# A change to a kernel

A Trainium2 kernel in raw Bass. Each change is traced through the code before it is run; then its result is given, and at the end why.

## The inputs

From the reference program:

~~~python
kernel_name = 'mk_flamingo_gated_d2_seqx_r4_414dc5'
~~~

The reference program's inputs, by name, type and shape:

~~~text
x: float32 [8, 112, 256]
ctx_768: float32 [8, 375, 192]
g_xattn: float32 [2]
g_ffn: float32 [2]
L0_xattn_Wq: float32 [256, 256]
L0_xattn_bq: float32 [256]
L0_xattn_Wk: float32 [192, 256]
L0_xattn_bk: float32 [256]
L0_xattn_Wv: float32 [192, 256]
L0_xattn_bv: float32 [256]
L0_xattn_Wo: float32 [256, 256]
L0_xattn_bo: float32 [256]
L0_ffn_ln_gamma: float32 [256]
L0_ffn_ln_beta: float32 [256]
L0_ffn_abel_w: float32 [256, 256]
L0_ffn_abel_b: float32 [256]
L0_ffn_moe_gate_w: float32 [256, 8]
L0_ffn_moe_gate_b: float32 [8]
L0_ffn_ew1: float32 [8, 256, 512]
L0_ffn_eb1: float32 [8, 512]
L0_ffn_ew2: float32 [8, 512, 256]
L0_ffn_eb2: float32 [8, 256]
L0_ffn_gens: float32 [3, 256, 256]
L0_ffn_gc_w: float32 [512, 1]
L0_ffn_gc_b: float32 [1]
L1_xattn_Wq: float32 [256, 1024]
L1_xattn_Wk: float32 [192, 1024]
L1_xattn_Wv: float32 [192, 1024]
L1_xattn_Wo: float32 [1024, 256]
L1_xattn_bo: float32 [256]
L1_xattn_q_down: float32 [256, 32]
L1_xattn_q_up: float32 [32, 1024]
L1_xattn_q_alpha: float32 [1]
L1_xattn_k_down: float32 [192, 32]
L1_xattn_k_up: float32 [32, 1024]
L1_xattn_k_alpha: float32 [1]
L1_xattn_v_down: float32 [192, 32]
L1_xattn_v_up: float32 [32, 1024]
L1_xattn_v_alpha: float32 [1]
L1_xattn_o_down: float32 [1024, 32]
L1_xattn_o_up: float32 [32, 256]
L1_xattn_o_alpha: float32 [1]
L1_xattn_Wk_ipa: float32 [192, 1024]
L1_xattn_Wv_ipa: float32 [192, 1024]
L1_ffn_Wg_s: float32 [512, 256]
L1_ffn_Wu_s: float32 [512, 256]
L1_ffn_Wd_s: float32 [256, 512]
L1_ffn_Wg: float32 [8, 512, 256]
L1_ffn_Wu: float32 [8, 512, 256]
L1_ffn_Wd: float32 [8, 256, 512]
L1_ffn_Wr: float32 [8, 256]
L1_ffn_rb: float32 [8]
~~~

## The kernel

This version passes the check below. Parts that the changes do not touch are left out, as marked.

~~~python
from contextlib import ExitStack
import concourse.bass as bass
from concourse import mybir
F32 = mybir.dt.float32
F16 = mybir.dt.float16
U32 = mybir.dt.uint32
ALU = mybir.AluOpType
ACT = mybir.ActivationFunctionType
AX = mybir.AxisListType
B, S, C = 8, 112, 256
KV, CKV = 375, 192
H = 16
# ... lines 13 to 20 left out
WS = 64.0
CLAMP = 10000.0
EPS = 1e-5
IPA = 4
# ... lines 25 to 27 left out
OS = 16.0
NP = H // 2
SQ, DEG = 2, 8
# ... lines 31 to 40 left out
NORM_LAG = 2
# ... lines 42 to 45 left out
NT = (2 * T - E) // SLOTS + E
STEPS = B + NT
PIECE = 512
PIECES = 6
PIECES0 = 4
CUTS0 = E * PIECES0
# ... lines 52 to 57 stand in the diff
class Layer:
    def __init__(self, index, dim):
        self.index, self.dim = index, dim
        self.width = H * dim
# ... lines 62 to 75 left out
        if index == 0:
            at = {0: 1, 1: 3, 2: 5, 3: 7, 4: 9, 5: 11}
            out_at = {0: 5, 1: 13}
        else:
            at = dict(enumerate((1, 1, 2, 3, 3, 4, 5, 6, 7, 7, 8, 12, 13, 13, 14, 15, 15)))
# ... lines 81 to 99 left out
def build(nc, a, out):
    ctx = ExitStack()
    with ctx:
# ... lines 103 to 106 left out
        X = sb("X", [S, B, C])
        Y = sb("Y", [S, B, C])
# ... lines 109 to 112 left out
        ST = sb("ST", [128, 2, STAGE_N])
# ... lines 114 to 118 left out
        KT = sb("KT", [128, 12288], F16)
        V = sb("V", [128, 2, 2, NCH, 1024], F16)
# ... lines 121 to 130 left out
        qflat = qz[:, :, :, :, :].rearrange("p a q h n -> p (a q h n)")
# ... lines 132 to 139 left out
        tg = sb("tg", [S, 4])
# ... lines 141 to 153 left out
        gam = sb("gam", [S, 4, C])
# ... lines 155 to 162 left out
        SP2 = ctx.enter_context(nc.psum_tensor("sp", [128, 2, 512], F32))
        TP2 = ctx.enter_context(nc.psum_tensor("tp", [128, 2, 512], F32))
        pb = [SP2[:, 0, :], SP2[:, 1, :], TP2[:, 0, :], TP2[:, 1, :]] + \
             [ctx.enter_context(nc.psum_tensor(f"pb{i}", [128, 512], F32))[:, :] for i in range(4, 8)]
        SB_, TB_, OBK, GB = pb[0:2], pb[2:4], pb[4:6], pb[6:8]
# ... lines 168 to 173 left out
        kT = [[KT[:, (2 * p + q) * 3000:(2 * p + q + 1) * 3000].rearrange("p (t k) -> p t k", t=8)
               for q in range(2)] for p in range(2)]
        VF = V[:, :, :, :, :].rearrange("p a b c d -> p (a b c d)")
        AB = VF[0:S, 7168:7168 + 2 * B * C].bitcast(F32).rearrange("p (b c) -> p b c", b=B)
# ... lines 178 to 184 stand in the diff
        cut_in = ZF[:, 0:2 * PIECE].rearrange("p (a n) -> p a n", a=2)
        cut_out = ZF[:, 2 * PIECE:4 * PIECE].bitcast(F16).rearrange("p (a q n) -> p a q n", a=2, q=2)
        zeros = W1[:, 0, 0:2 * C].bitcast(F32)
        W1F = W1[:, :, :].rearrange("p q n -> p (q n)")
        cF = cT[:, :, :, :].rearrange("p q k n -> p (q k n)")
        BLK = E * PIECE
        EARLY = [(cF, 0, 0, 2), (W1F[:, 0:BLK], 0, 2, 1), (W1F[:, 2 * BLK:3 * BLK], 0, 3, 1)]
        LATE = [(W1F[:, BLK:2 * BLK], 0, 4, 1), (W1F[:, 3 * BLK:4 * BLK], 0, 5, 1), (KT, 1, 0, 3), (VF, 1, 3, 3)]
# ... lines 193 to 196 left out
        HOMES0 = [(W1F, 0, 0, 4), (KT, 1, 0, 3), (VF, 1, 3, 1)]
# ... lines 198 to 202 left out
        ST1, at = ST[:, 1, :], 0
# ... lines 204 to 228 left out
        earlier = rs(112, E * E).rearrange("p (e f) -> p e f", e=E)
# ... lines 230 to 290 left out
        def context(k, g):
            c0, c1 = g * 4 * KV, (g + 1) * 4 * KV
# ... lines 293 to 315 left out
        LORA_CHUNKS = len(lora_parts)
        chunks1 = []
        for j, (c0, w, dst) in enumerate(lora_parts):
# ... lines 319 to 326 left out
        chunks = chunks0 + chunks1
        F0 = len(chunks0)
        def staged(n, c0, w):
            if F0 <= n < F0 + LORA_CHUNKS:
                home = (merge_at[0], merge_at[1], ZF[:, 1024:2048])[(n - F0) % 3]
                return home[0:chunks[n][0], c0:c0 + w]
            if n < F0:
                home = flat if n < NE else W1F.bitcast(F32)[:, C:]
                o = sum(chunk[1] for chunk in (early[:n] if n < NE else late[:n - NE]))
                return home[0:chunks[n][0], o + c0:o + c0 + w]
            o = (n - F0 - LORA_CHUNKS + 1) * 2048
            return flat[0:chunks[n][0], o + c0:o + c0 + w]
        def chunks_sync(sp, first, last):
            for n in range(first, last):
                if n >= F0 + STAGES:
                    sp.wait_ge(s["chunk_lo"], n - STAGES + 1)
                elif n >= F0:
                    sp.wait_ge(s["chunk_lo"], F0)
                sp.dma_start(staged(n, 0, chunks[n][1]), chunks[n][2]).then_inc(landing(n)[0], 16)
# ... lines 346 to 349 left out
        def chunk_arrived(eng, n):
            eng.wait_ge(*landing(n))
        NAMES = "qkvo"
        def factor_pairs(p):
            name, c0 = NAMES[p // 4], p % 4 * 512
# ... lines 355 to 366 left out
        def merge_product(pe, p):
            if p == 0:
                pe.wait_ge(s["chunk_lo"], F0 + LORA_CHUNKS)
# ... lines 370 to 384 left out
        def merge_hi(act, h):
# ... lines 386 to 388 left out
            act.activation(merge_cut[h % 2][0], merge_at[h % 2], ACT.Copy, scale=WS).then_inc(s["merge_hi"], 1)
# ... lines 390 to 419 left out
        def cut_hi(act, n):
            rows, cols, src, hi, lo, lora = chunks[n]
            chunk_arrived(act, n)
            act.activation(hi, staged(n, 0, cols), ACT.Copy,
                           scale=WS if n not in plain else 1.0).then_inc(s["chunk_hi"], 1)
        def lo_pieces(n):
            rows, cols, src, hi, lo, lora = chunks[n]
            return lo if isinstance(lo, list) else [(slice(0, rows), 0, cols, lo)]
        def cut_lo(dve, n, j):
            part, c0, w, dst = lo_pieces(n)[j]
            if j == 0:
                dve.wait_ge(s["chunk_hi"], n + 1)
            x = dve.scalar_tensor_tensor(dst, staged(n, c0, w)[part], WS if n not in plain else 1.0,
                                         chunks[n][3][part, c0:c0 + w], ALU.mult, ALU.subtract)
            if j == len(lo_pieces(n)) - 1:
                x.then_inc(s["chunk_lo"], 1)
# ... lines 436 to 443 left out
        NC0, NC1 = len(chunks0), len(chunks)
        FREE_NORM, EDGE_NORM = {0: 0, 3: 2}, (1, 3)
        SMALL0, SQRT0, TURN0 = (0, 6, 20, 26), (0, 1, 3, 4), (0, 4, 9, 13, 17)
        def norm_vector(dve, r, src, dst):
# ... lines 448 to 457 left out
            dve.tensor_scalar(lnc[:, 0, 0, :], mv[:, :, 1], EPS, None, ALU.add).then_inc(sm_, 1)
            reciprocal_root(dve, SMALL0[use] + 1, SQRT0[use] + 1, 1, slice(0, B))
            for b in range(B):
                dve.tensor_scalar(dst[:, b, :], src[:, b, :], mv[:, b, 0:1], lnc[:, 6, 0, b:b + 1],
                                  ALU.subtract, ALU.mult).then_inc(nn_, 1)
        def reciprocal_root(dve, small, root, sets, batches):
# ... lines 464 to 472 left out
            dve.tensor_scalar(of[5], of[4], -0.5, 1.5, ALU.mult, ALU.add).then_inc(sm_, 1)
# ... lines 474 to 485 left out
        def edge_stats(dve, l, b):
# ... lines 487 to 489 left out
            dve.bn_stats(stats[:, b, :], X[:, b, :]).then_inc(s["ln_stats"], 1)
            dve.wait_ge(s["ln_stats"], B * use + b + 1)
            dve.bn_aggr(mv[:, b, :], stats[:, b, :]).then_inc(s["ln_aggr"], 1)
        def edge_args(dve, l, part):
            batches = EDGE_PARTS[part]
            dve.wait_ge(s["ln_aggr"], B * EDGE_NORM[l] + batches.stop)
            dve.tensor_scalar(lnc[:, 0, 0, batches], mv[:, batches, 1], EPS, None, ALU.add).then_inc(s["ln_small"], 1)
# ... lines 497 to 515 left out
        def edge_once(dve, first, last, done):
            for b in range(first, last):
                dve.tensor_scalar(Y[:, b, :], X[:, b, :], mv[:, b, 0:1], lnc[:, 6, 0, b:b + 1], ALU.subtract, ALU.mult)\
                   .then_inc(done, 1)
# ... lines 520 to 537 left out
        def edge_turn_scalar(act, l, n):
            i, src, hi, _ = edge_turn_at(l, n)
            act.wait_ge(s["ln_tmm"], i + 1)
            act.activation(hi, src, ACT.Copy).then_inc(s["ln_thi"], 1)
        def edge_turn_vector(dve, l, n):
            i, src, hi, lo = edge_turn_at(l, n)
            dve.wait_ge(s["ln_thi"], i + 1)
            dve.scalar_tensor_tensor(lo, src, 1.0, hi, ALU.mult, ALU.subtract).then_inc(s["ln_tlo"], 1)
# ... lines 546 to 613 left out
        def front_done(L, bv, bs, which):
            F, U, _, _ = counts(L)
# ... lines 616 to 626 left out
        def context_products(w, j, cols, tokens):
            if w is WKV0:
                at = [w[:, n, j * C:(j + 1) * C][:, cols] for n in range(4)]
            else:
                first, second = (w[:, q, j * 2048:(j + 1) * 2048] for q in range(2))
                at = [first[:, 0:1024][:, cols], first[:, 1024:2048][:, cols], first[:, 1024:2048][:, cols],
# ... lines 633 to 635 left out
        def attention_tensor(pe, L):
# ... lines 637 to 644 left out
            def unit(kind, u, n, ns, bv, bs, behind=1):
# ... lines 646 to 672 left out
                elif u[0] == "i":
                    pe.wait_ge(g_free, front_done(L, bv, bs, "q"))
                    for h in range(H):
                        dst = bank[0:S, h * 2 * IPA:(h + 1) * 2 * IPA].rearrange("p (q j) -> p q j", q=2)
# ... lines 677 to 679 left out
                elif u[0] == "t":
                    if u[1] == 0:
                        pe.wait_ge(s[f"o_rd{l}"], (bv + 1) * L.groups)
                    for j in range(L.qt):
                        c0 = (u[1] * 4 + j) * 128
# ... lines 685 to 747 left out
            def batch(where, bv, bs):
                todo = unit_numbers(L, where, bv, bs)
                at = {u: ns for _, kind, u, n, ns, _ in todo if kind == "out"}
# ... lines 751 to 799 left out
        def attention_scalar(act, L):
            l = L.index
            g_mm, g_hi = s[f"g_mm{l}"], s[f"g_hi{l}"]
            def unit(kind, u, n, ns, bv, bs):
# ... lines 804 to 816 left out
                elif u[0] == "k":
                    act.activation(kT[bs % 2][0][:, u[1], 0:L.keys], bank[:, 0:L.keys], ACT.Copy,
                                   scale=1.0 / WS).then_inc(g_hi, 1)
# ... lines 820 to 823 left out
                else:
                    g = u[1]
                    act.activation(OT[:, 0, g * L.qt:(g + 1) * L.qt, :],
                                   bank[:, 0:L.qt * S].rearrange("p (t n) -> p t n", t=L.qt), ACT.Copy,
                                   scale=OS if l else 1.0)\
# ... lines 829 to 891 left out
        def attention_vector(dve, L):
# ... lines 893 to 895 left out
            F, U, _, _ = counts(L)
            EARLIER, ALL = 2 * F + (B - 2) * U, 2 * F + (B - 2) * U + 2 * len(L.out)
            TAIL = ALL - len(L.out)
            def unit(kind, u, n, ns, nh, bv, bs):
# ... lines 900 to 934 left out
                else:
# ... lines 936 to 938 left out
                    dve.tensor_reduce(sc, bank[0:S, 0:H * 2 * IPA].rearrange("p (h q j) -> p h j q", h=H, q=2),
                                      AX.X, ALU.add).then_inc(s["ipa_sc1"], 1)
                    dve.wait_ge(s["ipa_sc1"], bv + 1)
                    dve.tensor_reduce(si[:, 0, :], sc, AX.X, ALU.max).then_inc(s["ipa_m1"], 1)
                    dve.wait_ge(s["ipa_m1"], bv + 1)
                    dve.tensor_tensor(zi[:, 0, :, :], sc, bc(si[:, 0, :].unsqueeze(2), [S, H, IPA]),
                                      ALU.subtract).then_inc(s["ipa_z1"], 1)
# ... lines 946 to 948 left out
            def ipa_rest(bv, bs):
                dve.wait_ge(s["ipa_e1"], bv + 1)
                dve.tensor_reduce(si[:, 1, :], zi[:, 1, :, :], AX.X, ALU.add).then_inc(s["ipa_s1"], 1)
# ... lines 952 to 980 left out
            def normalise(bv, bs, g):
# ... lines 982 to 987 left out
                if l == 0:
                    whole = OBK[gs % 2][0:S, 0:H * 17].rearrange("p (h d) -> p h d", h=H)
                    dve.reciprocal(rinv[:, heads], whole[:, :, 16]).then_inc(s["r_done0"], 1)
# ... lines 991 to 996 left out
                dve.tensor_reduce(ob, halves, AX.X, ALU.add).then_inc(s[f"halves{l}"], 1)
            def batch(where, bv, bs):
                todo = unit_numbers(L, where, bv, bs)
                for p in range(NP):
# ... lines 1001 to 1003 left out
                    for j in range(2):
# ... lines 1005 to 1010 left out
                        for g in range(L.groups) if j == 0 else ():
                            at = (g + 1) * L.grouped // 2 - 1 + NORM_LAG
# ... lines 1013 to 1072 left out
        def piece_gpsimd(pool, n, part):
            whole, hi, lo = cut_in[:, n % 2, :], cut_out[:, n % 2, 0, :], cut_out[:, n % 2, 1, :]
            if part == 0:
                pool.wait_ge(s["piece_in"][n % 2], 16 * (n // 2 + 1))
                pool.tensor_scalar(whole, whole, WS, None, ALU.mult).then_inc(s["cut_up"], 1)
            elif part == 1:
# ... lines 1079 to 1081 left out
                pool.tensor_copy(hi, whole).then_inc(s["cut_hi"], 1)
            else:
                pool.wait_ge(s["cut_hi"], n + 1)
                pool.tensor_tensor(lo, whole, hi, ALU.subtract).then_inc(s["cut_lo"], 1)
# ... lines 1086 to 1091 left out
        def piece_fetch(sp, n):
            if n >= 2:
                sp.wait_ge(s["cut_lo"], n - 1)
            sp.dma_start(cut_in[:, n % 2, :], piece_homes(n)[0]).then_inc(s["piece_in"][n % 2], 16)
        def piece_store(sp, n):
            sp.wait_ge(s["cut_lo"], n + 1)
# ... lines 1098 to 1113 left out
        def weights0_sync(sp, homes, e):
            for home, q, c, n in homes:
                dst = home[:, 0:n * BLK].rearrange("p (c m) -> p c m", c=n)[:, :, e * PIECE:(e + 1) * PIECE]
                sp.dma_start(dst, cut0_dram[e, :, q, c:c + n, :]).then_inc(s["routed_in"][0], 16)
# ... lines 1118 to 1160 left out
        def attention_sync(sp, L):
# ... lines 1162 to 1171 left out
            for b in range(B):
# ... lines 1173 to 1177 left out
                for j, n in enumerate(here):
# ... lines 1179 to 1189 left out
        ci_sb = KT[:, 8192:8192 + 4 * B * IPA].rearrange("p (q k n) -> p q k n", q=2, k=2)
        def own_context(dve):
            dve.wait_ge(s["below_set"], 2)
            for q in range(2):
# ... lines 1194 to 1199 stand in the diff
                pairs = context_products(WI1, 0, slice(t * 128, (t + 1) * 128), lambda q, k: ci_sb[:, q, k, :])
                for i, (w, c) in enumerate(pairs):
                    mm = pe.matmul(IB[0][:, t * B * IPA:(t + 1) * B * IPA], w, c, start=(i == 0), stop=(i == 4))
            mm.then_inc(s["ipa_mm"], 1)
            for w in range(2):
                pairs = context_products(WI1, 1, slice(w * 512, (w + 1) * 512), lambda q, k: ci_sb[:, q, k, :])
                for i, (weight, c) in enumerate(pairs):
                    mm = pe.matmul(IB[1 + w][0:B * IPA, :], c, weight, start=(i == 0), stop=(i == 4))
                mm.then_inc(s["ipa_mm"], 1)
        def ipa_scalar(act):
            act.wait_ge(s["ipa_mm"], 1)
            act.activation(KI[:, 0, :, :].rearrange("p t n -> p (t n)"), IB[0][:, 0:8 * B * IPA], ACT.Copy,
                           scale=1.0 / WS).then_inc(s["ipa_hi"], 1)
            for w in range(2):
                act.wait_ge(s["ipa_mm"], 2 + w)
                act.activation(vi_sb[:, w * 512:(w + 1) * 512], IB[1 + w][0:B * IPA, :], ACT.Copy, scale=1.0 / WS)\
                   .then_inc(s["ipa_hi"], 1)
        def ipa_vector(dve):
            dve.wait_ge(s["ipa_hi"], 1)
            dve.scalar_tensor_tensor(KI[:, 1, :, :].rearrange("p t n -> p (t n)"), IB[0][:, 0:8 * B * IPA], 1.0 / WS,
                                     KI[:, 0, :, :].rearrange("p t n -> p (t n)"),
                                     ALU.mult, ALU.subtract).then_inc(s["ipa_lo"], 1)
            for w in range(2):
                dve.wait_ge(s["ipa_hi"], 2 + w)
                dve.scalar_tensor_tensor(vi_sb2[:, w * 512:(w + 1) * 512], IB[1 + w][0:B * IPA, :], 1.0 / WS,
                                         vi_sb[:, w * 512:(w + 1) * 512], ALU.mult, ALU.subtract)\
# ... lines 1226 to 1248 left out
        def router_scalar(act, l):
            if l == 0:
                act.wait_ge(s["rt_sm_0"], 2)
                act.activation(w12[:, 0, :], w12[:, 2, :], ACT.Sigmoid).then_inc(s["rt_act_0"], 1)
# ... lines 1253 to 1256 left out
        def abel_tensor(pe):
            for b in range(B):
# ... lines 1259 to 1262 left out
                if b >= 2:
                    pe.wait_ge(s["f_act_0"], b - 1)
# ... lines 1265 to 1273 left out
        def abel_scalar(act):
            for b in range(B):
                act.wait_ge(s["f_mm_0"], b + 1)
                act.activation(AB[:, b, :], GB[b % 2][0:S, 0:C], ACT.Gelu, scale=1.0 / WS).then_inc(s["f_act_0"], 1)
# ... lines 1278 to 1316 left out
        def route_vector(dve, l):
# ... lines 1318 to 1337 left out
            if l == 0:
                dve.tensor_tensor(w12[:, 2, :], m8[:, :, 0], m8[:, :, 1], ALU.subtract).then_inc(sm, 1)
                dve.wait_ge(s["rt_act_0"], 1)
                dve.tensor_scalar(w12[:, 1, :], w12[:, 0, :], -1.0, 1.0, ALU.mult, ALU.add).then_inc(sm, 1)
            else:
                dve.wait_ge(s["rank_cleared"], 2)
                for j in range(2):
                    dve.tensor_scalar(share[:, j, :], m8[:, :, j], tg[:, 3:4], None, ALU.mult).then_inc(sm, 1)
# ... lines 1346 to 1355 left out
            dve.tensor_reduce(used, several[:, :, 0:7], AX.X, ALU.add).then_inc(done, 1)
# ... lines 1357 to 1360 left out
            dve.tensor_reduce(base, several, AX.X, ALU.add).then_inc(done, 1)
# ... lines 1362 to 1369 left out
            dve.tensor_reduce(slot, where, AX.X, ALU.add).then_inc(done, 1)
        def owner_vector(dve, l):
            done, d0 = s["rank"], 10 * l
            dve.tensor_tensor(upto, base, used, ALU.add).then_inc(done, 1)
# ... lines 1374 to 1377 left out
            dve.tensor_reduce(owner, at_most, AX.X, ALU.add).then_inc(done, 1)
# ... lines 1379 to 1451 left out
        def table_end_vector(dve, l):
# ... lines 1453 to 1463 left out
            dve.tensor_tensor(slot_empty[:, :], slot_place[:, :], slot_empty[:, :], ALU.add).then_inc(done, 1)
# ... lines 1465 to 1470 left out
            dve.scalar_tensor_tensor(slot_weight[:, :], TAB[:, NT:2 * NT], 1.0 / (WS * HS), slot_weight[:, :],
                                     ALU.mult, ALU.add).then_inc(done, 1)
# ... lines 1473 to 1503 left out
        def bias_vector(dve):
            dve.wait_ge(s["bias_mm"], 1)
            dve.tensor_copy(b1T[:, :], pb[0][0:E * NM, 0:128]).then_inc(s["bias_set"], 1)
            dve.wait_ge(s["bias_mm"], 2)
            dve.tensor_copy(tile_bias, pb[1][:, 0:NM * NT]).then_inc(s["bias_set"], 1)
        def tiles0_tensor(pe):
# ... lines 1510 to 1535 left out
            def down(i):
# ... lines 1537 to 1539 left out
                dst = YB[i % 2][:, 0:C]
                for q in range(2):
                    if i == 0 and q == 0:
                        pe.wait_ge(s["sel_set"], 4)
                    pe.matmul(dst, bc(sel16[:, i:i + 1], [E, SLOTS]), eb2[:, q, :], start=(q == 0), stop=False)
                n = 0
                for k in range(NM):
                    for qa, qb in PARTS:
                        w = block0_of[qb, 2 + k // 2][:, bass.ds(owner_of[i] * PIECE + k % 2 * C, C)]
                        mm = pe.matmul(dst, hTs0[:, i % 2, qa, k, :], w, start=False, stop=(n == 3 * NM - 1))
# ... lines 1550 to 1552 left out
            for i in range(NT + 1):
# ... lines 1554 to 1556 left out
                    up(i)
                if i >= 1:
                    down(i - 1)
                expm_tensor(pe, units_beside(i))
# ... lines 1561 to 1567 stand in the diff
                act.wait_ge(s["up_mm0"], i - 2)
            act.activation(xsT0[:, i % 3, 0, :, :], XB[:, 0:C].rearrange("p (k n) -> p k n", k=2), ACT.Copy)\
               .then_inc(s["x_hi"], 1)
        def cut_x0_vector(dve, i):
            dve.wait_ge(s["x_hi"], i + 1)
            dve.scalar_tensor_tensor(xsT0[:, i % 3, 1, :, :], XB[:, 0:C].rearrange("p (k n) -> p k n", k=2), 1.0,
                                     xsT0[:, i % 3, 0, :, :], ALU.mult, ALU.subtract).then_inc(s["x_lo"], 1)
        def tiles0_scalar(act):
            def give(i):
# ... lines 1577 to 1581 left out
                act.activation(ys0[:, i % 2, :], YB[i % 2][:, 0:C], ACT.Copy, scale=slot_weight[:, i:i + 1])\
# ... lines 1583 to 1585 left out
            for i in range(NT + 1):
                if i + 1 < NT:
                    cut_x0_scalar(act, i + 1)
                if i < NT:
# ... lines 1590 to 1592 left out
                    for m in range(NM):
                        x = act.activation(hf0[:, i % 2, m * SLOTS:(m + 1) * SLOTS],
                                           pb[i % 2][:, m * SLOTS:(m + 1) * SLOTS], ACT.Gelu,
                                           bias=tile_bias[:, m * NT + i:m * NT + i + 1], scale=1.0 / WS)
# ... lines 1597 to 1599 left out
                expm_scalar(act, units_beside(i))
                if i < LORA_CHUNKS:
                    cut_hi(act, F0 + i)
                for h in HIGHS[i]:
                    merge_hi(act, h)
        def tiles0_vector(dve):
            cut_x0_vector(dve, 0)
# ... lines 1607 to 1614 stand in the diff
                        dve.wait_ge(s["y_mm"], i - 1)
                    hi = hTs0[:, i % 2, 0, :, :].rearrange("p k n -> p (k n)")
                    dve.tensor_scalar(hi, hf0[:, i % 2, :], HS, None, ALU.mult).then_inc(s["h_hi"], 1)
                    dve.wait_ge(s["h_hi"], i + 1)
                    dve.scalar_tensor_tensor(hTs0[:, i % 2, 1, :, :].rearrange("p k n -> p (k n)"), hf0[:, i % 2, :],
                                             HS, hi, ALU.mult, ALU.subtract).then_inc(s["h_lo"], 1)
                expm_vector(dve, units_beside(i))
                if i < LORA_CHUNKS:
                    cut_lo(dve, F0 + i, 0)
# ... lines 1624 to 1627 left out
        def tiles0_sync(sp):
            sp.wait_ge(s["chunk_lo"], F0 + LORA_CHUNKS)
# ... lines 1630 to 1636 left out
        def tiles_tensor(pe):
            owner_of = {}
            def weight(t, q, c, c0, n):
# ... lines 1640 to 1749 left out
        def tiles_vector(dve):
            for t in range(STEPS + 2):
# ... lines 1752 to 1760 left out
                for u in rows_ahead(t):
                    dve.wait_ge(s["x_hi"], NT + u + 1)
                    dve.scalar_tensor_tensor(xsT[:, u % 2, 1, :, :], XB[:, 0:C].rearrange("p (k n) -> p k n", k=2), 1.0,
                                             xsT[:, u % 2, 0, :, :], ALU.mult, ALU.subtract).then_inc(s["x_lo"], 1)
# ... lines 1765 to 1781 left out
        def combine_vector(dve, pair):
# ... lines 1783 to 1786 left out
            for n, part in enumerate((Y, second1)):
                if n:
                    dve.wait_ge(s["ffn"], FFN0 + 2 * pair + 1)
                dve.tensor_tensor(X[:, two, :], X[:, two, :], part[:, two, :], ALU.add).then_inc(s["ffn"], 1)
        def weights_sync(sp, homes, first=0, last=E):
            for home, q, c, n in homes:
                for e in range(first, last):
                    dst = home[:, 0:n * BLK].rearrange("p (c m) -> p c m", c=n)[:, :, e * PIECE:(e + 1) * PIECE]
                    sp.dma_start(dst, cut_dram[e + 1, :, q, c:c + n, :]).then_inc(s["routed_in"][1], 16)
        def tiles_sync(sp, loaded):
# ... lines 1797 to 1805 left out
            for pair in range(4):
                for side, part in enumerate((Y, second1)):
# ... lines 1808 to 1811 left out
            for pair in range(4):
                sp.wait_ge(s["ffn"], FFN0 + 2 * pair + 2)
                two = slice(2 * pair, 2 * pair + 2)
                sp.dma_start(out[two].rearrange("b s c -> s b c"), X[:, two, :]).then_inc(s["x_in"], 16)
        EU = []
        for t in range(DEG - 1, 0, -1):
            EU += [("horner", g, t) for g in range(3)]
        for _ in range(SQ):
            EU += [("turn", g, 0) for g in range(3)] + [("square", g, 0) for g in range(3)]
# ... lines 1821 to 1828 stand in the diff
        def expm_tensor(pe, units):
            for n in units:
                kind, g, t = EU[n]
                bank = exp_bank(n)
                if n == 0:
                    pe.wait_ge(s["e_lo"], 4)
# ... lines 1835 to 1844 stand in the diff
                    for c in range(2):
                        for m in range(2):
                            mm = pe.transpose(bank[:, c * 256 + m * 128:c * 256 + (m + 1) * 128],
                                              RF[:, g, m, c * 128:(c + 1) * 128], identf[:, :])
                else:
                    left = BT if kind == "horner" else RT
                    right = 2 if kind == "pair" else g
                    for m in range(2):
                        i = 0
                        for k in range(2):
                            if kind == "horner" and k == 1:
                                c0 = m * 256 + m * 128
                                pe.matmul(bank[:, c0:c0 + 128], eyes[:, 0, :], eyes[:, t - 1, :],
                                          start=False, stop=False)
                            for qa, qb in PARTS:
                                mm = pe.matmul(bank[:, m * 256:(m + 1) * 256], left[:, qa, g, k, m * 128:(m + 1) * 128],
                                               R16[:, qb, right, k, :], start=(i == 0), stop=(i == 5))
                                i += 1
                mm.then_inc(s["e_mm"], 1)
        GT = VF[:, 7168:7168 + 3072].bitcast(F32).rearrange("p (g n) -> p g n", g=3)
        def expm_first_scalar(act):
            act.wait_ge(s["e_in"], 32)
            act.activation(BT[:, 0, :, :, :].rearrange("p g k n -> p g (k n)"), GT, ACT.Copy,
                           scale=WS / 2 ** SQ).then_inc(s["e_hi"], 1)
            for g in range(3):
                act.wait_ge(s["e_f"], 3 + g + 1)
                act.activation(R16[:, 0, g, :, :], RF[:, g, :, :], ACT.Copy).then_inc(s["e_hi"], 1)
        def expm_scalar(act, units):
            for n in units:
                kind, g, t = EU[n]
                act.wait_ge(s["e_mm"], n + 1)
# ... lines 1876 to 1883 stand in the diff
                dve.tensor_scalar(RF[:, g, :, :].rearrange("p k n -> p (k n)"), RF[:, g, :, :].rearrange("p k n -> p (k n)"),
                                  WS / 2 ** SQ / DEG, None, ALU.mult).then_inc(s["e_f"], 1)
            for g in range(3):
                dve.wait_ge(s["e_f"], g + 1)
                for k in range(2):
                    diag = RF[:, g, k, k * 128:(k + 1) * 128]
                    x = dve.scalar_tensor_tensor(diag, identf[:, :], WS, diag, ALU.mult, ALU.add)
                x.then_inc(s["e_f"], 1)
        def expm_parts_vector(dve):
            dve.wait_ge(s["e_hi"], 1)
            dve.scalar_tensor_tensor(BT[:, 1, :, :, :].rearrange("p g k n -> p g (k n)"), GT,
                                     WS / 2 ** SQ, BT[:, 0, :, :, :].rearrange("p g k n -> p g (k n)"),
                                     ALU.mult, ALU.subtract).then_inc(s["e_lo"], 1)
            for g in range(3):
                dve.wait_ge(s["e_hi"], 2 + g)
                dve.tensor_tensor(R16[:, 1, g, :, :], RF[:, g, :, :], R16[:, 0, g, :, :], ALU.subtract)\
                   .then_inc(s["e_lo"], 1)
        def eyes_vector(dve):
            for t in range(1, DEG):
                x = dve.tensor_scalar(eyes[:, t - 1, :], identf[:, :], WS * t, None, ALU.mult)
            x.then_inc(s["eyes_set"], 1)
        def expm_vector(dve, units):
            for n in units:
                kind, g, t = EU[n]
                src = exp_bank(n)[:, :].rearrange("p (k n) -> p k n", k=2)
                r = 2 if kind == "pair" else g
                dve.wait_ge(s["e_hi"], 4 + n + 1)
                if n in KEPT:
                    dve.wait_ge(s["e_lo"], 4 + n - 2)
                    dve.tensor_scalar(RF[:, g, :, :], src, unit_scale(n), None, ALU.mult).then_inc(s["e_f"], 1)
# ... lines 1914 to 1929 stand in the diff
            dve.tensor_tensor(back0[:, half, :], back0[:, half, :], second0[:, half, :], ALU.add)\
               .then_inc(s["back_sum"], 1)
        def mix_tensor(pe, turned):
            pe.wait_ge(s["ln_tlo"], turned)
            pe.wait_ge(s["e_lo"], 4 + len(EU))
            for b in range(B):
# ... lines 1936 to 1938 left out
                for k in range(2):
                    for qa, qb in PARTS:
                        mm = pe.matmul(GB[b % 2][0:S, 0:C], xT[:, qa, k, b * S:(b + 1) * S], R16[:, qb, 2, k, :],
# ... lines 1942 to 1970 stand in the diff
                    dve.wait_ge(s["mix"], done + b - 2 + 1)
                dve.tensor_tensor_reduce(junk[:, b % 2, :], Z[:, b, :], gam[:, 3, :], 1.0, 0.0, ALU.mult,
                                         ALU.add, zz[:, 2, b:b + 1]).then_inc(s["mix"], 1)
            pieces_stored(dve, FIRST_LAYER)
            for b in range(B):
                dve.wait_ge(s["f_mm_0"], B + b + 1)
                dve.scalar_tensor_tensor(Z[:, b, :], GB[b % 2][0:S, 0:C], 1.0 / WS, AB[:, b, :], ALU.mult,
                                         ALU.subtract).then_inc(s["f_dve_0"], 1)
# ... lines 1979 to 1981 left out
            dve.wait_ge(s["mix"], done + B)
            dve.tensor_tensor(zz[:, 0, :], zz[:, 0, :], zz[:, 2, :], ALU.add).then_inc(s["mix"], 1)
            dve.wait_ge(s["f_act_0"], B + 1)
            dve.tensor_scalar(zz[:, 2, :], zz[:, 1, :], tg[:, 1:2], None, ALU.mult).then_inc(s["mix"], 1)
            dve.wait_ge(s["mix"], done + B + 2)
            for b in range(B):
                dve.scalar_tensor_tensor(X[:, b, :], Z[:, b, :], zz[:, 2, b:b + 1], X[:, b, :], ALU.mult,
                                         ALU.add).then_inc(s["ffn"], 1)
# ... lines 1990 to 1993 left out
        def _(sp):
            sp.dma_start(X[:, :, :], a["x"].rearrange("b s c -> s b c")).then_inc(s["x_in"], 16)
            chunks_sync(sp, 0, 2)
            sp.dma_start(tg[:, :], a["gates"].partition_broadcast(S)).then_inc(s["small_in"], 16)
            chunks_sync(sp, 2, NE)
            sp.wait_ge(s["chunk_lo"], 1)
            chunks_sync(sp, NE, NE + 3)
            sp.wait_ge(s["chunk_lo"], 3)
            chunks_sync(sp, NE + 3, NC0)
            sp.wait_ge(s["chunk_lo"], NE)
            sp.dma_start(lora_s[:, :], a["alphas"].partition_broadcast(128)).then_inc(s["chunk_in"][2], 16)
            sp.dma_start(gam[:, :, :], a["vecs"].partition_broadcast(S)).then_inc(s["chunk_in"][2], 16)
# ... lines 2006 to 2036 left out
            sp.wait_ge(s["ffn"], FFN0)
# ... lines 2038 to 2041 left out
        def _(pool):
# ... lines 2043 to 2059 left out
            pool.wait_ge(s["ident_set"], 5)
            ranks_gpsimd(pool)
            attention_gpsimd(pool, layers[0])
            pool.wait_ge(s["g_free0"], G_ALL[0])
# ... lines 2064 to 2069 stand in the diff
            rows_gpsimd(pool, 1)
        @block.scalar
        def _(act):
            norm_scalar(act, 0)
            act.wait_ge(s["small_in"], 16)
            act.activation(tg[:, :], tg[:, :], ACT.Tanh).then_inc(s["tanh_done"], 1)
            cut_hi(act, 0)
# ... lines 2077 to 2081 left out
            expm_first_scalar(act)
            router_scalar(act, 0)
            act.wait_ge(s["e_lo"], 1)
            abel_scalar(act)
# ... lines 2086 to 2093 stand in the diff
            turn_scalar(act, 3)
            act.wait_ge(s["const_set"], 1)
            attention_scalar(act, layers[1])
            act.wait_ge(s["ln_norm"], B * 4)
            act.dma_start(rows_dram[1][0:T, :].rearrange("(b s) c -> s b c", b=B), Y[:, :, :]).then_inc(s["rows_out"], 16)
# ... lines 2099 to 2101 left out
        def _(dve):
# ... lines 2103 to 2106 left out
            norm_vector(dve, 0, X, Y)
            cut_lo(dve, 0, 0)
# ... lines 2109 to 2111 left out
            dve.tensor_scalar(tgs[:, 0:1], tg[:, 0:1], 1.0 / WS, None, ALU.mult).then_inc(s["lora_scale"], 1)
            dve.tensor_scalar(tgs[:, 1:2], tg[:, 2:3], 1.0 / (WS * OS), None, ALU.mult).then_inc(s["lora_scale"], 1)
# ... lines 2114 to 2120 left out
            table_end_vector(dve, 0)
            owner_vector(dve, 0)
            bias_vector(dve)
            expm_vector(dve, range(HEAD))
# ... lines 2125 to 2133 stand in the diff
            ipa_vector(dve)
            turn_vector(dve, 3)
            dve.wait_ge(s["const_set"], 1)
            attention_vector(dve, layers[1])
# ... lines 2138 to 2140 left out
        def _(pe):
            pe.wait_ge(s["ident_set"], 2)
            turn_tensor(pe, 0, Y, halves_of(0))
            pe.wait_ge(s["ln_tlo"], 4)
            pe.wait_ge(s["chunk_lo"], NE)
# ... lines 2146 to 2152 left out
                router_tensor(pe, 0, part)
            abel_tensor(pe)
            bias_tensor(pe)
# ... lines 2156 to 2165 stand in the diff
            pe.wait_ge(s["ln_tlo"], TURN0[4])
            pe.wait_ge(s["w1_in"], 16 * 8)
            pe.wait_ge(s["ipa_lo"], 3)
# ... lines 2169 to 2236 left out
~~~

## The check

Each version is built for the chip and then run in the instruction-level simulator with its race detector on. The run must end, and the outputs must be finite and agree with the reference within bounds. A version can fail by a data race, a semaphore race, a deadlock, NaN or inf, wrong values, a read of memory that it has not written, or a refusal by the build. The simulator fills memory that was never written with NaN and refuses most reads of bytes that still belong to an earlier tile.

## Change 1, to the kernel above

~~~diff
--- before.py
+++ after.py
@@ -52,6 +52,7 @@
 CUTS = CUTS0 + (E + 1) * PIECES
 FIRST_LAYER = 48
 HEAD = 2
+DOUBLE = 6
 FRONT = 5
 SIDE = 1024
 WLOW = 2048.0
@@ -178,7 +179,8 @@
         junk = qflat[0:S, 7168 - 4 * C:7168].bitcast(F32).rearrange("p (b c) -> p b c", b=2)
         def factors(home):
             return home.rearrange("p (q g k n) -> p q g k n", q=2, g=3, k=2)
-        BT, R16, RT = factors(VF[:, 4096:7168]), factors(qflat[:, 3072:6144]), factors(KT[:, 8448:11520])
+        BT, R16 = factors(VF[:, 4096:7168]), factors(qflat[:, 3072:6144])
+        RT = BT
         RF = qflat[:, 0:3072].bitcast(F32).rearrange("p (g k n) -> p g k n", g=3, k=2)
         eyes = VF[:, 11264:11264 + (DEG - 1) * 128].rearrange("p (t n) -> p t n", n=128)
         ZF = ZA[:, :, :].rearrange("p b c -> p (b c)")
@@ -1194,6 +1196,21 @@
                 for k in range(2):
                     dve.tensor_copy(ci_sb[:, q, k, :].rearrange("p (b n) -> p b n", b=B), cI[q][k])\
                        .then_inc(s["ipa_ctx"], 1)
+        def own_cut_scalar(act, j):
+            n = F0 + LORA_CHUNKS + j
+            whole = staged(n, 0, chunks[n][1])
+            chunk_arrived(act, n)
+            act.activation(whole, whole, ACT.Copy, scale=WS).then_inc(s["rt_act_0"], 1)
+            act.wait_ge(s["rt_act_0"], 2 + j)
+            act.activation(chunks[n][3], whole, ACT.Copy).then_inc(s["chunk_hi"], 1)
+        def own_cut_gpsimd(pool, j):
+            n = F0 + LORA_CHUNKS + j
+            pool.wait_ge(s["chunk_hi"], n + 1)
+            for i, (part, c0, w, dst) in enumerate(lo_pieces(n)):
+                if i or j:
+                    pool.wait_ge(s["chunk_lo"], F0 + LORA_CHUNKS + 2 * j + i)
+                pool.tensor_tensor(dst, staged(n, c0, w)[part], chunks[n][3][part, c0:c0 + w], ALU.subtract)\
+                    .then_inc(s["chunk_lo"], 1)
         IB = pb[0:3]
         def ipa_tensor(pe):
             for t in range(8):
@@ -1561,7 +1578,8 @@
                 for p in PRODUCTS[i]:
                     merge_product(pe, p)
         def units_beside(i):
-            return range(min(HEAD + i, HORNER), min(HEAD + i + 1, HORNER))
+            n = HEAD + i + min(i, DOUBLE)
+            return range(min(n, TAIL_UNITS), min(n + (2 if i < DOUBLE else 1), TAIL_UNITS))
         def cut_x0_scalar(act, i):
             act.wait_ge(s["x_mm"], i + 1)
             if i >= 3:
@@ -1607,8 +1625,8 @@
             for i in range(NT + 1):
                 if i + 1 < NT:
                     cut_x0_vector(dve, i + 1)
-                if 1 <= i <= B:
-                    edge_once(dve, i - 1, i, s["ffn"])
+                if 2 <= i < 2 * B + 2:
+                    residual_vector(dve, (i - 2) // 2, i % 2)
                 if i < NT:
                     dve.wait_ge(s["h_act0"], i + 1)
                     if i >= 2:
@@ -1821,8 +1839,9 @@
         EU += [("turn", 0, 0), ("turn", 1, 0), ("pair", 1, 0), ("pair", 0, 0)]
         KEPT = [n for n, (kind, g, t) in enumerate(EU) if kind == "square" or (kind == "horner" and t == 1)]
         HORNER = 3 * (DEG - 1)
+        TAIL_UNITS = HEAD + DOUBLE + NT + 1
         def exp_bank(n):
-            return pb[2 + n % 2] if n < HORNER else pb[n % 3]
+            return pb[2 + n % 2] if n < TAIL_UNITS else pb[n % 3]
         def unit_scale(n):
             kind, g, t = EU[n]
             return {"horner": 1.0 / (WS * max(t, 1)), "turn": 1.0}.get(kind, 1.0 / WS)
@@ -1835,10 +1854,10 @@
                     pe.wait_ge(s["eyes_set"], 1)
                 if kind == "pair":
                     pe.wait_ge(s["e_lo"], 4 + n)
-                elif HORNER <= n < HORNER + 3:
-                    pe.wait_ge(s["e_lo"], 4 + HORNER)
+                elif TAIL_UNITS <= n < TAIL_UNITS + 3:
+                    pe.wait_ge(s["e_lo"], 4 + TAIL_UNITS)
                 elif n >= 2:
-                    pe.wait_ge(s["e_lo"], 4 + n - (1 if n < HORNER else 2))
+                    pe.wait_ge(s["e_lo"], 4 + n - (1 if n < TAIL_UNITS else 2))
                 if kind == "turn":
                     last = [i for i, k in enumerate(KEPT) if k < n and EU[k][1] == g][-1]
                     pe.wait_ge(s["e_f"], 6 + last + 1)
@@ -1876,8 +1895,6 @@
                 act.activation((RT if kind == "turn" else R16)[:, 0, 2 if kind == "pair" else g, :, :],
                                exp_bank(n)[:, :].rearrange("p (k n) -> p k n", k=2), ACT.Copy, scale=unit_scale(n))\
                    .then_inc(s["e_hi"], 1)
-                if n in (25, 29):
-                    cut_hi(act, F0 + LORA_CHUNKS + (n - 25) // 4)
         def expm_first_vector(dve):
             dve.wait_ge(s["e_in"], 32)
             for g in range(3):
@@ -1914,16 +1931,10 @@
                 part = (RT if kind == "turn" else R16)[:, :, r, :, :]
                 dve.scalar_tensor_tensor(part[:, 1, :, :], src, unit_scale(n), part[:, 0, :, :], ALU.mult,
                                          ALU.subtract).then_inc(s["e_lo"], 1)
-                if n == 22:
+                if n == TAIL_UNITS:
                     own_context(dve)
-                if n in (28, 31, 34):
-                    cut_lo(dve, F0 + LORA_CHUNKS + (n - 28) // 6, (n - 28) // 3 % 2)
-                if n == HORNER + 1:
-                    gate_abel_vector(dve)
-                if n == HORNER + 4:
-                    residual_abel_vector(dve)
-                if n in (len(EU) - 5, len(EU) - 3):
-                    back_sum_vector(dve, (n - len(EU) + 5) // 2)
+                if n >= len(EU) - 2:
+                    back_sum_vector(dve, n - len(EU) + 2)
         def back_sum_vector(dve, g):
             dve.wait_ge(s["sum_in"][g], 32)
             half = slice(4 * g, 4 * g + 4)
@@ -1942,29 +1953,30 @@
                                        start=(i == 0), stop=(i == 5))
                         i += 1
                 mm.then_inc(s["f_mm_0"], 1)
-        def gate_abel_vector(dve):
-            dve.tensor_tensor(gam[:, 2, :], gam[:, 2, :], gam[:, 3, :], ALU.add).then_inc(s["mix"], 1)
-            dve.wait_ge(s["mix"], 1)
-            dve.wait_ge(s["f_act_0"], B)
-            for b in range(B):
-                if b >= 2:
-                    dve.wait_ge(s["mix"], 1 + b - 2 + 1)
+        def residual_vector(dve, b, part):
+            at = 1 + 3 * b
+            if part == 0:
+                if b == 0:
+                    dve.tensor_tensor(gam[:, 2, :], gam[:, 2, :], gam[:, 3, :], ALU.add).then_inc(s["mix"], 1)
+                    dve.wait_ge(s["f_act_0"], B)
+                dve.wait_ge(s["mix"], at)
+                edge_once(dve, b, b + 1, s["ffn"])
                 dve.tensor_tensor_reduce(junk[:, b % 2, :], AB[:, b, :], gam[:, 2, :], 1.0, 0.0, ALU.mult,
                                          ALU.add, zz[:, 0, b:b + 1]).then_inc(s["mix"], 1)
-        def residual_abel_vector(dve):
-            dve.wait_ge(s["ffn"], B)
-            dve.tensor_tensor(Y[:, :, :], Y[:, :, :], AB[:, :, :], ALU.add).then_inc(s["mix"], 1)
-            dve.wait_ge(s["mix"], B + 2)
-            dve.scalar_tensor_tensor(X[:, :, :].rearrange("p b c -> p (b c)"), Y[:, :, :].rearrange("p b c -> p (b c)"),
-                                     tg[:, 1:2], X[:, :, :].rearrange("p b c -> p (b c)"), ALU.mult, ALU.add)\
-               .then_inc(s["mix"], 1)
-            dve.wait_ge(s["mix"], B + 3)
+            else:
+                dve.wait_ge(s["ffn"], b + 1)
+                dve.tensor_tensor(Y[:, b, :], Y[:, b, :], AB[:, b, :], ALU.add).then_inc(s["mix"], 1)
+                dve.wait_ge(s["mix"], at + 2)
+                dve.scalar_tensor_tensor(X[:, b, :], Y[:, b, :], tg[:, 1:2], X[:, b, :], ALU.mult, ALU.add)\
+                   .then_inc(s["mix"], 1)
+        RESIDUAL = 1 + 3 * B
         def mix_scalar(act):
-            act.wait_ge(s["mix"], 2 * B + 4)
+            act.wait_ge(s["mix"], RESIDUAL + B + 1)
             act.activation(zz[:, 1, :], zz[:, 0, :], ACT.Sigmoid, bias=gc_b[:, 0:1], scale=1.0)\
                .then_inc(s["f_act_0"], 1)
         def mix_vector(dve):
-            done = B + 3
+            done = RESIDUAL
+            dve.wait_ge(s["mix"], done)
             def gate(b):
                 dve.wait_ge(s["f_dve_0"], b + 1)
                 if b >= 2:
@@ -2064,6 +2076,8 @@
             pool.memset(cT[K2:128, 1, 1, :], 0.0).then_inc(s["below_set"], 1)
             pool.wait_ge(s["below_set"], 2)
             rows_gpsimd(pool, 0)
+            for j in range(2):
+                own_cut_gpsimd(pool, j)
             pool.wait_ge(s["ffn"], FFN0)
             pool.memset(qflat, 0.0).then_inc(s["const_set"], 1)
             attention_gpsimd(pool, layers[1])
@@ -2086,8 +2100,10 @@
             for n in range(HEAD):
                 expm_scalar(act, [n])
             tiles0_scalar(act)
-            expm_scalar(act, range(HORNER, len(EU)))
+            expm_scalar(act, range(TAIL_UNITS, len(EU)))
             turn_scalar(act, 2)
+            for j in range(2):
+                own_cut_scalar(act, j)
             ipa_scalar(act)
             mix_scalar(act)
             norm_scalar(act, 3)
@@ -2125,9 +2141,8 @@
             tiles0_vector(dve)
             for h in [h for i in range(NT + 1, NT + 4) for h in LOWS[i]]:
                 merge_lo(dve, h)
-            expm_vector(dve, range(HORNER, len(EU)))
+            expm_vector(dve, range(TAIL_UNITS, len(EU)))
             turn_vector(dve, 2)
-            cut_lo(dve, F0 + LORA_CHUNKS + 1, 1)
             mix_vector(dve)
             dve.wait_ge(s["ffn"], FFN0)
             norm_vector(dve, 3, X, Y)
@@ -2156,10 +2171,10 @@
             expm_tensor(pe, range(HEAD))
             tiles0_tensor(pe)
             pe.wait_ge(s["y_rd"], NT)
-            expm_tensor(pe, range(HORNER, len(EU)))
+            expm_tensor(pe, range(TAIL_UNITS, len(EU)))
             turn_tensor(pe, 2, back0, [(s["back_sum"], g + 1) for g in range(2)])
             mix_tensor(pe, TURN0[3])
-            pe.wait_ge(s["chunk_lo"], NC1)
+            pe.wait_ge(s["chunk_lo"], NC1 + 2)
             pe.wait_ge(s["ipa_ctx"], 4)
             ipa_tensor(pe)
             turn_tensor(pe, 3, Y, halves_of(3))
~~~

### Trace

1. Inventory, in diff order.
- `DOUBLE = 6` is new.
- `RT` moves from `KT[:, 8448:11520]` onto `BT`, `VF[:, 4096:7168]`.
- `own_cut_scalar` and `own_cut_gpsimd` are new: `chunk_in`, `rt_act_0`, `chunk_hi`, `chunk_lo`.
- `units_beside` gives two units for i < 6.
- `tiles0_vector` calls `residual_vector` for 2 <= i < 18 instead of `edge_once`.
- `TAIL_UNITS` replaces `HORNER` in `exp_bank` and the tensor waits.
- Inline `cut_hi`, `cut_lo`, gate and residual calls go; `own_context` moves to unit `TAIL_UNITS`, `back_sum_vector` to the last two units.
- The `mix` counts are rebased on `RESIDUAL`.
- Pool and Scalar call the new cuts, and PE waits `chunk_lo` for `NC1 + 2`.

2. Sizes. KT has 12288 columns and `HOMES0` gives it three blocks. With BLK = E * 512, E = 8 fills it exactly. T = 8 * 112 = 896. The `SLOTS` definition is left out; four 128-wide groups in a 512-wide bank fit SLOTS = 128, so NT = 1784 // 128 + 8 = 21. `TAIL_UNITS` = 2 + 6 + 21 + 1 = 30. `EU` has 21 horner units, turn 21-23, square 24-26, turn 27-29, square 30-32, turn 33-34, pair 35-36: 37 in all.

3. Are all units issued once? i = 0 gives n = 2, units 2, 3. i = 5 gives 12, 13. i = 6 gives n = 14, one unit. i = 13 gives 21, i = 21 gives 29. The head does 0, 1 and the tail 30-36. No gap or repeat, on PE, Scalar and Vector alike.

4. Can a turn overwrite `BT` too early? Unit 21 writes `RT[:, 0, 0]`, which is `BT` group 0, last read by horner unit 18. Scalar waits `e_mm` for n + 1 = 22, and the Trainium skill's TensorE page states that matmuls complete in program order, so unit 18 has finished reading. Units 22 and 23 follow the same pattern against 19 and 20. The low half is written by Vector only after `e_hi`. Keeping RT in KT would have struck the `HOMES0` weights; the new place avoids that, since the layer 0 piece in VF covers only 0:4096. GT and AB start at 7168, eyes at 11264. Who else writes VF 4096:7168 between unit 21 and unit 36 is partly in left-out lines; no printed writer does.

5. Banks and waits below 30. Unit n uses `pb[2 + n % 2]` and waits `e_lo` for 4 + n - 1, meaning units through n - 2 are finished. That frees the bank. Data: horner n needs n - 3; square 24 needs turn 21; turn 27 needs RF from 24 and waits `e_f` for 6 + 3 + 1 = 10, which is the fourth kept write. All met.

6. Banks from 30. Units 30, 31, 32 go to banks 0, 1, 2 and wait `e_lo` for 34, so units 0-29 are all evacuated. Banks 0 and 1 last held the up products, and `pe.wait_ge(s["y_rd"], NT)` comes before the tail. Unit 33 reuses bank 0 after `e_lo` 35 (unit 30 read), 34 reuses bank 1 after 36. Pair 35 waits 39, pair 36 waits 40, hence everything before them. Clean.

7. Do two units per trip deadlock? At i = 0 PE units 2 and 3 need units 0 and 1, done in the head. At i = 1 units 4, 5 need 2, 3, which Scalar and Vector process at their own trip 0, needing only PE's trip 0. At i = 6 unit 14 needs 12. No trip asks for its own later result.

8. `residual_vector`: b = 0 at i = 2. The gam add brings `mix` to 1, the wait `at` = 1 passes, the reduction makes 2. At i = 3 the wait on `ffn` 1 passes, Y add makes 3, wait `at + 2` = 3, X makes 4. b = 1: at = 4. b = 7 runs at i = 16, 17 with at = 22 and ends at 25 = `RESIDUAL`. `i % 2` agrees with the halves. `junk[b % 2]` is rewritten only after wait 1 + 3b, which covers b - 2. X is rewritten only after the `edge_once` that reads it has signalled `ffn`.

9. Inputs of the residual. AB is closed by `dve.wait_ge(s["f_act_0"], B)`; `abel_scalar` runs on Scalar before `tiles0_scalar`, so it arrives. `junk` is qflat 6144:7168; R16 ends at 6144, so they touch but do not overlap. gam arrives by DMA on `chunk_in[2]` and is now read at i = 2 rather than after the loop. The removed gate held no gam wait either, and the `landing` thresholds and lines 2114-2120 are left out, so the ordering line cannot be read here. This stays a risk, not a finding.

10. Rebased counts. `mix_vector` begins at 25; eight gates bring 33, the sum 34. `mix_scalar` waits 25 + 8 + 1 = 34. The later `done + B + 2` = 35 is the scaled zz. `ffn` still receives 8 + 8 before the `FFN0` consumers.

11. Own cuts. After the router `rt_act_0` is 1 in the printed branch. j = 0 makes 2 and waits 2; j = 1 makes 3 and waits 3, so the second activation reads finished data. Pool waits `chunk_hi` n + 1, which follows both. Its operands are SBUF f32 and f16, the same mix as `pool.tensor_tensor(lo, whole, hi, ALU.subtract)`, with no PSUM. Scaling by 64 before the split equals the old formula, as it is a power of two.

12. `chunk_lo` mixes Vector and Pool increments. Is that a semaphore race? Scalar reaches the cuts only after unit 36, which needs `e_lo` 34; Vector's unit 29 lies after all `cut_lo` of the LoRA chunks. So Vector's F0 + LORA_CHUNKS increments are complete before Pool's first. Pool then waits +1, +2, +3 before its next pieces. The removed calls show two pieces per chunk, so the end is four rather than two above: `NC1 + 2`. A hidden wait on plain `NC1` would be weak, but none is printed; chunk DMA waits stay under the LoRA total if STAGES is 3 as the three staging homes suggest.

13. Cycle search. PE passes `mix_tensor` and waits for Pool; Pool waits for Scalar's cut, which needs `turn_scalar(2)`, fed by `back_sum_vector` at units 35 and 36. Those need `sum_in` and `rows_gpsimd(pool, 0)`, which stands before the cuts on Pool. Scalar's `ipa_scalar` needs PE, whose `ipa_ctx` 4 comes from Vector at unit 30. Vector in `mix_vector` later needs `mix_scalar`, after `ipa_scalar`; its inputs need nothing more of Vector. No cycle.

14. `own_context` writes KT 8192:8320. Its unit 30 waits `e_hi` 35, hence PE's unit 30, which is after the tiles that read KT as weights. Closed.

15. Weighing: the aliasing of `BT` is the riskiest new access and is closed by the `e_mm` wait in `expm_scalar` with in-order matmuls. Counts and banks add up. What remains is unseen: the gam arrival, tenants of VF and of junk during the tiles, and hidden `chunk_lo` waits. If one of these fails, a data race would show first. The forecast is a pass.

Verdict before the run: it passes the check (chance of passing: 77 in 100).

### Result

The version passed the check. It also gave the right result on a Trainium2 chip.

## Why change 1 passed

A near version failed with a data race:

~~~text
RaceCondition: Serialization hazard (Pool instruction with Q7 core 4 reading SBUF partitions 64-79 then Pool instruction with Q7 core 0 reading SBUF partitions 64-79): the earlier instruction is Pool instruction #245 and engine Pool is only synchronized with Pool instructions through #202 when the current instruction issues; two Q7 cores both reading, or both writing, the same 16 SBUF partitions at the same time can corrupt data and hang the Pool engine (seen on trn2 hardware). Make the Pool engine wait for the earlier instruction's completion before it issues the current one.
Earlier instruction:
[cut]
~~~

From that version to this one:

~~~diff
--- before.py
+++ after.py
@@ -1207,7 +1207,9 @@
             n = F0 + LORA_CHUNKS + j
             pool.wait_ge(s["chunk_hi"], n + 1)
-            for part, c0, w, dst in lo_pieces(n):
-                x = pool.tensor_tensor(dst, staged(n, c0, w)[part], chunks[n][3][part, c0:c0 + w], ALU.subtract)
-            x.then_inc(s["chunk_lo"], 1)
+            for i, (part, c0, w, dst) in enumerate(lo_pieces(n)):
+                if i or j:
+                    pool.wait_ge(s["chunk_lo"], F0 + LORA_CHUNKS + 2 * j + i)
+                pool.tensor_tensor(dst, staged(n, c0, w)[part], chunks[n][3][part, c0:c0 + w], ALU.subtract)\
+                    .then_inc(s["chunk_lo"], 1)
         IB = pb[0:3]
         def ipa_tensor(pe):
@@ -2173,5 +2175,5 @@
             turn_tensor(pe, 2, back0, [(s["back_sum"], g + 1) for g in range(2)])
             mix_tensor(pe, TURN0[3])
-            pe.wait_ge(s["chunk_lo"], NC1)
+            pe.wait_ge(s["chunk_lo"], NC1 + 2)
             pe.wait_ge(s["ipa_ctx"], 4)
             ipa_tensor(pe)
~~~

The place that could most easily have broken is the row of back-to-back Pool subtractions in `own_cut_gpsimd`. The message gives the rule: two Q7 cores reading the same 16 SBUF partitions at once is a hazard unless Pool waits for the earlier instruction. Cores are counted from the operand's start partition. Core 4 on partitions 64-79 therefore means a start at 0, and core 0 on 64-79 a start at 64.

The near version issued the pieces of a chunk with no wait between them and only the last had `then_inc`. Its `chunk_hi` wait follows Scalar, not Pool's own earlier work. The pair is likely two pieces of one chunk; the message does not name them, and their partition slices are left out.

Here every piece increments `chunk_lo`, and `if i or j:` makes each later one wait for `F0 + LORA_CHUNKS + 2 * j + i`: base plus 1, 2 and 3. Vector's share is complete by then, so each value needs every earlier Pool piece. Four increments replace two, hence `NC1 + 2` on PE. Keeping `NC1` there with the new increments would release PE after two of four pieces (not run).

The check and the chip run both passed.

The trace in hindsight. The forecast was right. The forecast rested on the sums of steps 3 to 14, which recount correctly save one. Step 12 reads "unit 36, which needs `e_lo` 34"; pair 36 waits `4 + n`, which is 40, as step 6 had it. The order it argued for still holds.

Step 12 counted Pool's waits "+1, +2, +3" correctly but never said what they guard, the overlap of Q7 cores; step 15 named the `BT` alias as riskiest instead.

Steps 4, 9 and 12 rested on left-out lines (VF writers, the arrival of `gam`, `LORA_CHUNKS`), and step 12 guessed `STAGES`; step 2 assumed E and `SLOTS`. The pass settles the `gam`, VF and hidden `chunk_lo` doubts for the simulator.

To carry over. When a change moves split work onto Pool as several consecutive instructions, check whether operands with different start partitions put different Q7 cores on the same partitions, both reading or both writing, and, if so, that a Pool wait that covers the earlier one's completion or an explicit Pool drain stands between; then recount every consumer of the semaphore that gained increments.
